# A change to a kernel

A Trainium2 kernel in raw Bass. Each change is traced through the code before it is run; then its result is given, and at the end why.

## The inputs

From the reference program:

~~~python
kernel_name = 'mk_gnn_resnorm_d4_gnn_r8_f2c5f4'
~~~

The reference program's inputs, by name, type and shape:

~~~text
x: float32 [12500, 64]
src: int32 [200000]
dst: int32 [200000]
edge_attr_64: float32 [200000, 64]
edge_type_8: int32 [200000]
edge_weight: float32 [200000]
L0_gnn_W_self: float32 [64, 64]
L0_gnn_W_neigh: float32 [64, 64]
L0_gnn_bias: float32 [64]
L1_gnn_W1: float32 [64, 64]
L1_gnn_b1: float32 [64]
L1_gnn_W2: float32 [64, 64]
L1_gnn_b2: float32 [64]
L2_gnn_W: float32 [64, 128]
L2_gnn_b: float32 [64]
L2_gnn_gamma: float32 [64]
L2_gnn_beta: float32 [64]
L3_gnn_W_self: float32 [64, 64]
L3_gnn_b_self: float32 [64]
L3_gnn_W: float32 [8, 64, 64]
L3_gnn_att_src: float32 [8, 64]
L3_gnn_att_dst: float32 [8, 64]
L3_gnn_bias: float32 [8, 64]
~~~

## The kernel

This version passes the check below. Parts that the changes do not touch are left out, as marked.

~~~python
import concourse.bass as bass
from concourse import mybir
from contextlib import ExitStack
N, E, D, R = 12500, 200000, 64, 8
P, S = 128, 8
GE = P * S
G = -(-E // GE)
EP = G * GE
Q = 4
IT = G // Q
W = 128
NW = -(-N // W)
NP = NW * W
FW = 32
BT = 7
NB = NW // BT
BC = BT * W
# ... lines 18 to 20 left out
HROW = 72
T = EP // P
SG = G // 2
# ... lines 24 to 26 left out
H = 64
# ... lines 28 to 37 left out
WEIGHTS = [("ws65", (65, 64)), ("wn", (64, 64)), ("w1", (64, 64)), ("b1", (64, 1)), ("w2b", (65, 64)),
# ... lines 39 to 41 left out
def program(nc, x, src_p, dst_p, type_p, weight_p, dst_f, type_f, dst_c, dst_w, type_w, edge_attr, weights, out):
# ... lines 43 to 46 left out
    rel_d = dram("rel_d", (NP * R, HROW))
    he_d = dram("he_d", (G, P, S * HROW))
# ... lines 49 to 51 left out
    with ExitStack() as ctx:
        sb = lambda n, s, d=f32: ctx.enter_context(nc.sbuf_tensor(n, s, d))
        ps = lambda n, s: ctx.enter_context(nc.psum_tensor(n, s, f32))
        sem = lambda n: ctx.enter_context(nc.semaphore(n))
        ident, iota = sb("ident", [128, 128]), sb("iota", [128, W])
# ... lines 57 to 66 stand in the diff
        ea = sb("ea", [P, Q, S, D])
        msg = sb("msg", [P, 2, S, HROW])
        oh = sb("oh", [P, 2, S, W])
        dstf, edge_w, typef = [sb(n, [P, G + 1, S]) for n in ("dstf", "edge_w", "typef")]
        trip, trip_s = sb("trip", [128, T * 3]), sb("trip_s", [128, T * 3])
        drow, oht = sb("drow", [128, 2, GE], i16), sb("oht", [128, S * W], bf16)
        toh, sel, sel2 = sb("toh", [P, 2, S, R]), sb("sel", [P, S, 2, 3 * R]), sb("sel2", [P, S, 2])
        own_rel, own_group = sb("own_rel", [CR, 1]), sb("own_group", [CR, CH])
        rec = sb("rec", [P, S * CH])
        sum_t = sb("sum_t", [128, NP + W - FW])
        deg = sb("deg", [128, NW])
        dtab = sb("dtab", [128, NW, 2 * R])
        win = sb("win", [1, 3, G + 1], i32)
        falls, falls_i = sb("falls", [P, 2]), sb("falls_i", [1, 1], i32)
        ones_col = sb("ones_col", [128, 1])
# ... lines 82 to 88 stand in the diff
            for n in shape:
                size *= n
            flat, names = buf[:, at:at + size], "abc"[:len(shape)]
            return flat.rearrange(f"p ({' '.join(names)}) -> p {' '.join(names)}", **dict(zip(names, shape)))
        xd = part_of(work, 0, 2, BT, D + 1)
        ya, yb = part_of(work, 910, BT, D), part_of(work, 1358, BT, D)
        yo, stage = part_of(work, 1806, 2, BT, D), part_of(work, 2702, 2, BC)
        r1, r2 = sb("r1", [128, BT]), sb("r2", [128, BT])
        sd, self_w = sb("sd", [128, BT, 2 * R]), sb("self_w", [128, BT, R])
        bn, bnm = sb("bn", [D, 25, 6]), sb("bnm", [D, 6])
# ... lines 99 to 108 left out
        hst = sum_t[:, 0:2 * BT * R * HROW].rearrange("p (u t r c) -> p u t r c", u=2, t=BT, r=R)
# ... lines 110 to 132 left out
        p_sum, p_tr = p_all[:, 0:2, :], p_all[:, 2:4, :]
        p_a, p_b = ps("p_a", [128, 2, 512]), ps("p_b", [128, 2, 512])
# ... lines 135 to 140 stand in the diff
        s_prep, s_patch, s_sdw = sem("s_prep"), sem("s_patch"), sem("s_sdw")
        s_key, s_keyst, s_zero = sem("s_key"), sem("s_keyst"), sem("s_zero")
# ... lines 143 to 147 left out
        s_held = [sem(f"s_held{u}") for u in range(2)]
        s_pre, s_msg = sem("s_pre"), sem("s_msg")
# ... lines 150 to 156 stand in the diff
        s_leaky = sem("s_leaky")
        s_gap, s_exp, s_parts, s_back = sem("s_gap"), sem("s_exp"), sem("s_parts"), sem("s_back")
# ... lines 159 to 163 left out
        NS = 6
        s_tail = sem("s_tail")
        s_xs = [sem(f"s_xs{u}") for u in range(2)]
        s_xfree = [sem(f"s_xfree{n}") for n in range(NS)]
        s_tr = {n: sem(f"s_tr{n}") for n in (0, 1, 2, 4, 5)}
        s_stage = {n: sem(f"s_stage{n}") for n in (0, 1, 2, 4, 5)}
        s_mid = {n: sem(f"s_mid{n}") for n in (1, 2, 3, 5)}
        s_act = {n: sem(f"s_act{n}") for n in (1, 2, 3, 4)}
        s_mm = [sem(f"s_mm{n}") for n in range(NS)]
        s_sqrt_in, s_sqrt = sem("s_sqrt_in"), sem("s_sqrt")
        roots_upto = {0: 0, 1: 2 * NB, 3: 3 * NB, 5: 4 * NB}
        s_y = {n: sem(f"s_y{n}") for n in (0, 1, 3, 4, 5)}
        s_yst = [sem(f"s_yst{u}") for u in range(2)]
# ... lines 177 to 184 stand in the diff
        s_turn = sem("s_turn")
        block = ctx.enter_context(nc.Block())
        class Chain:
# ... lines 188 to 192 left out
            def add(self, ins):
                ins.then_inc(self.s, 1)
                self.n += 1
            def wait(self):
                self.eng.wait_ge(self.s, self.n)
            def __call__(self, ins):
                self.add(ins)
                self.wait()
        def wait_reg(eng, s, v):
            eng.wait_ge(s, v)
            eng.sem_inc(s_turn, 1)
# ... lines 204 to 228 left out
        def two_step(eng, first, second):
            def snap(v):
                return v if isinstance(v, int) else eng.snap(v)
            first(0, 0, 0)
            with eng.Fori(0, NI - 1) as it:
                first(it, 1, snap(it * 2 + 1))
                second(it, 0, snap(it * 2))
                first(snap(it + 1), 0, snap(it * 2 + 2))
                second(it, 1, snap(it * 2 + 1))
# ... lines 238 to 243 stand in the diff
            return buf[:, bass.ds(g, 1), :].rearrange("p a s -> p (a s)")
        def bc(ap, *shape):
            return ap.to_broadcast(list(shape))
        def by_tile(ap, width):
            return bc(ap.unsqueeze(2), P, S, width)
        def nodes(b, width=BC, at=0):
            return bass.ds(b * BC + at, width)
        X = [x, x1_d, x2_d, x2_d, x3_d, x3_d]
        Y = {0: x1_d, 1: x2_d, 3: x3_d, 5: out}
        NI = NB // 2
        stored = {0: 0, 1: 1, 3: 2, 4: 3, 5: 4}
        @block.sync
        def _(sp):
# ... lines 257 to 261 left out
                sp.dma_start(idx[:, q, :], src_p[:, q, :]).then_inc(s_idx[q], 16)
            sp.dma_start(src_i, src_p.rearrange(flat)).then_inc(s_load[3], 16)
# ... lines 264 to 276 stand in the diff
                wait_reg(sp, s_free[q], it + (2 + IT * n))
                sp.dma_start(idx[:, q, :], source[:, bass.ds(it * Q + (Q + q), 1), :]
# ... lines 279 to 283 left out
            def dense_io(n):
                r0 = (NB - 1) * BC
                def load(u, b):
                    sp.dma_start(xs[:, u, :, :], rows(X[n], b)).then_inc(s_xs[u], 16)
                def load_last():
# ... lines 289 to 293 left out
                    sp.dma_start(xs[:, 1, 0:TAIL_TILES, :], x[r0:r0 + TAIL_TILES * W, :]
                                 .rearrange("(t p) d -> p t d", p=W)).then_inc(s_xs[1], 16)
                def store(u, it, b):
                    if n in Y:
                        sp.dma_start(rows(Y[n], b), yo[:, u, :, :]).then_inc(s_yst[u], 16)
                    elif n == 4:
                        sp.dma_start(rel_d[bass.ds(b * BC * R, BC * R), :]
                                     .rearrange("(t p r) c -> p t (r c)", p=W, r=R),
                                     hst[:, u, :, :, :].rearrange("p t r c -> p t (r c)")).then_inc(s_yst[u], 16)
# ... lines 303 to 309 left out
                def give(u, it, b, last=False):
                    if n == 2:
                        return
                    wait = wait_reg if not isinstance(b, int) else (lambda e, s, v: e.wait_ge(s, v))
                    wait(sp, s_y[n], b + 1)
                    if n == 4:
                        wait(sp, s_act[n], b + 1)
# ... lines 317 to 320 left out
                    wait(sp, s_yst[u], it * 16 + 16 * (1 + NI * stored[n]))
                    sp.sem_inc(s_yfree[n], 1)
                used, credit = (s_tr[4], 0) if n == 4 else (s_xfree[n], 2)
                if n:
                    sp.wait_ge(s_xfree[n - 1], NB + 2)
# ... lines 326 to 335 left out
                sp.wait_ge(used, NB - 2 + credit)
# ... lines 337 to 402 left out
            with sp.If(out_of_order(sp)):
                sp.wait_ge(s_sum[4], 1)
# ... lines 405 to 438 left out
        def _(pool):
            nc.gpsimd.memset(ident[:, :], 0.0).then_inc(s_const, 1)
# ... lines 441 to 444 left out
            nc.gpsimd.iota(iota[:, :], pattern=[[1, W]], base=0, channel_multiplier=0, **exact).then_inc(s_const, 1)
# ... lines 446 to 469 left out
            with pool.Fori(0, NI) as it:
                for u in range(2):
                    wait_reg(pool, s_self, it * 2 + (u + 1))
                    width = R * D // 2
# ... lines 474 to 481 left out
        def _(act):
            def square_root(n, b, k, per):
                wait_reg(act, s_sqrt_in, b * per + (roots_upto[n] + k + 1))
                if k == per - 1:
                    nc.scalar.activation(r2[:, :], r2[:, :], ACT.Sqrt, bias=eps_col[:, 0:1], scale=1.0 / D)\
                        .then_inc(s_sqrt, 1)
                else:
                    nc.scalar.activation(r1[:, :], r1[:, :], ACT.Sqrt).then_inc(s_sqrt, 1)
            act.wait_ge(s_vconst, 2)
            act.wait_ge(s_sum[0], 1)
            def stage_in(n, width):
# ... lines 493 to 501 stand in the diff
                def take(it, u, b):
                    for k in range(per):
                        square_root(n, b, k, per)
                return take
            two_step(act, stage_in(0, D + 2), roots(0, 2))
# ... lines 507 to 519 left out
            with act.Fori(0, NI) as it:
                for u in range(2):
                    b = act.snap(it * 2 + u)
                    wait_reg(act, s_mm[2], b + 1)
                    wait_reg(act, s_tr[2], b + 3)
                    nc.scalar.activation(stage[0:D + 1, u, :], p_tr_flat[0:D + 1, 0:BC], ACT.Copy)\
                        .then_inc(s_stage[2], 1)
# ... lines 527 to 529 left out
            def scale_shift(it, u, b):
                wait_reg(act, s_mid[3], b + 1)
                nc.scalar.activation(stage[0:D, u, :], sum_t[0:D, nodes(b)], ACT.Identity,
                                     bias=bnm[:, 4:5], scale=bnm[:, 3:4]).then_inc(s_act[3], 1)
            two_step(act, scale_shift, roots(3, 1))
# ... lines 535 to 551 stand in the diff
            below, above = dtab_v[1][0:64, :, :], dtab_v[1][64:128, 0:NW - 1, :]
            act.dma_start(below, dtab[64:128, :, :]).then_inc(s_shifted, 16)
            act.dma_start(above, dtab[0:64, 1:NW, :]).then_inc(s_shifted, 16)
            act.wait_ge(s_zero, 2)
            def free_slot(it, i):
                wait_for(act, s_scan_copy, it * BODY + (i + 1))
                wait_for(act, s_hest[i % Q], it * (16 * BODY // Q) + 16 * (i // Q + 1))
                act.sem_inc(s_free[i % Q], 1)
            def landed(it, i):
# ... lines 561 to 564 left out
                nc.scalar.activation(score[0:P, bass.ds(t + 1, 1), 0, :].rearrange("p a s -> p (a s)"),
                                     gat[:, q, :, D], ACT.Copy).then_inc(s_scan_copy, 1)
# ... lines 567 to 603 left out
            with act.If(out_of_order(act)):
                act.wait_ge(s_again_exp, 1)
                nc.scalar.activation(any_den, any_self, ACT.Exp).then_inc(s_exp, 1)
                for k in range(2):
                    with act.Fori(0, G) as g:
                        _, cnt, cum = group_windows(act, 1, g)
# ... lines 610 to 613 left out
            act.wait_ge(s_sum[5], 1)
            two_step(act, stage_in(5, HROW), roots(5, 1))
        @block.tensor
        def _(pe):
            pe.wait_ge(s_const, 2)
            pe.wait_ge(s_cols, 1)
            for c in range(6):
                for a in range(2):
                    at, bank = (c % 2) * G + a * SG, p_b[0:1, 0, :] if c > 3 else p_a[0:1, c // 2, :]
# ... lines 623 to 629 stand in the diff
            ins.then_inc(s_sdw, 1)
            pe.wait_ge(s_falls, 1)
            nc.tensor.matmul(p_b[0:1, 1, 0:P], falls[:, 0:1], ident[0:P, 0:P], start=True, stop=True).then_inc(s_rows, 1)
            pe.wait_ge(s_win, 1)
            pe.wait_ge(s_patch, 64)
            def sum_pass(n, width, ready, lhs):
                with pe.Fori(0, IT) as it:
                    for q in range(Q):
                        _, cnt, cum = group_windows(pe, 0, it * Q + q)
                        ready(it, q)
                        with pe.Fori(0, cnt) as k:
                            for s in range(S):
                                if s % (S // 2) == 0:
                                    pe.wait_ge(s_oh[n][s // (S // 2)], cum + k + 1)
                                ins = nc.tensor.matmul(p_sum[0:width, 0, 0:W], lhs(q, s), oh[:, 0, s, :],
                                                       start=(s == 0), stop=(s == S - 1))
                            ins.then_inc(s_agg[n], 1)
            def transposes(n, width, src):
                for t in range(BT):
                    ins = nc.tensor.transpose(p_tr[0:width, t // 4, (t % 4) * W:(t % 4 + 1) * W], src(t), ident[:, :])
                ins.then_inc(s_tr[n], 1)
            def tile(buf, u, t, k):
                return buf[0:k, u, t * W:(t + 1) * W]
            sum_pass(0, D + 2, lambda it, q: wait_reg(pe, s_msg, it * Q + (q + 1)), lambda q, s: msg[:, q % 2, s, 0:D + 2])
            def turn_rows(n):
                def take(it, u, b):
                    wait_reg(pe, s_xs[u], it * 16 + 16 * (1 + NI * n))
# ... lines 657 to 662 stand in the diff
                for t in range(BT):
                    nc.tensor.matmul(p_a[:, u, t * D:(t + 1) * D], tile(xt, u, t, D + 1), wt["ws65"][:, :],
                                     start=True, stop=True)
                    ins = nc.tensor.matmul(p_b[:, u, t * 66:(t + 1) * 66], tile(stage, u, t, 66), wn66[:, :],
                                           start=True, stop=True)
                ins.then_inc(s_mm[0], 1)
            with pe.Fori(0, NI) as it:
                for u in range(2):
                    b = pe.snap(it * 2 + u)
                    turn_rows(0)(it, u, b)
                    products0(it, u, b)
            sum_pass(1, D, lambda it, q: wait_reg(pe, s_msg, it * Q + (G + q + 1)), lambda q, s: msg[:, q % 2, s, 0:D])
            def layer1(it, u, b):
                wait_reg(pe, s_xs[u], it * 16 + 16 * (1 + NI * 1))
                wait_reg(pe, s_stage[1], b + 1)
                transposes(1, D, lambda t: xs[:, u, t, :])
                wait_reg(pe, s_stage[1], b + 2)
                wait_reg(pe, s_xfree[1], b + 1)
# ... lines 681 to 684 left out
            def layer2(it, u, b):
# ... lines 686 to 689 left out
                ins.then_inc(s_mm[1], 1)
# ... lines 691 to 697 left out
            pe.wait_ge(s_sum[2], 1)
            with pe.Fori(0, NI) as it:
                for u in range(2):
                    b = pe.snap(it * 2 + u)
                    wait_reg(pe, s_act[2], b + 1)
                    wait_reg(pe, s_stage[2], b + 1)
                    transposes(2, D + 1, lambda t: xd[:, u, t, :])
                    wait_reg(pe, s_stage[2], b + 2)
                    wait_reg(pe, s_mid[2], b + 1)
                    for h, bank in ((0, p_a), (1, p_b)):
                        nc.tensor.matmul(bank[0:D, u, 0:HB], wd65[:, :], stage[0:D + 1, u, h * HB:(h + 1) * HB],
                                         start=True, stop=False)
                        ins = nc.tensor.matmul(bank[0:D, u, 0:HB], wj66[:, :], sum_t[0:D + 2, nodes(b, HB, h * HB)],
                                               start=False, stop=True)
                    ins.then_inc(s_mm[2], 1)
            with pe.Fori(0, NI) as it:
                for u in range(2):
                    b = pe.snap(it * 2 + u)
                    wait_reg(pe, s_mid[3], b + 3)
                    wait_reg(pe, s_xfree[3], b + 1)
                    for t in range(BT):
                        ins = nc.tensor.transpose(p_b[:, u, t * D:(t + 1) * D], tile(xt, u, t, D), ident[0:D, 0:D])
# ... lines 720 to 738 stand in the diff
                    wait_reg(pe, s_oh[3][0], cum + k + 1)
                    w = within(first + k * 2, 2 * NW - 1)
                    table = dtab3.rearrange("p w v c k r -> p (w v) (c k r)")[:, bass.ds(w, 1), :]
                    table = table.rearrange("p a e -> p (a e)")
                    for s in range(S):
                        ins = nc.tensor.matmul(p_sum[:, 0, s * 6 * R:(s + 1) * 6 * R], oht_tile[:, :, s], table,
                                               start=True, stop=True)
                    ins.then_inc(s_agg[3], 1)
            def aggregate(a, u):
                wait_for(pe, s_msg, a + (2 * G + 1))
                wait_for(pe, s_more, a + 1)
                for s in range(S):
                    ins = nc.tensor.matmul(p_b[0:HROW, 0, 0:W], msg[:, u, s, :], oh[:, u, s, :],
# ... lines 752 to 756 left out
            def lay_scores(k):
# ... lines 758 to 760 left out
                width = H // S
# ... lines 762 to 771 left out
            def back(buf, o):
                part = buf[:, H:H + GE].rearrange("q (p s) -> q p s", s=S)
# ... lines 774 to 797 left out
            with pe.If(out_of_order(pe)):
                with pe.Fori(0, G) as g:
                    for h in range(2):
                        wait_reg(pe, s_any_acc, g * 2 + (h + 1))
                        nc.tensor.matmul(p_a[0:1, 0, 0:HE], ones_col[:, :], any_alpha, start=True, stop=True)\
                            .then_inc(s_any_sum, 1)
                sum_pass(5, HROW, lambda it, q: wait_reg(pe, s_msg, it * Q + (3 * G + q + 1)),
# ... lines 805 to 826 stand in the diff
            vec = nc.vector
            for q in range(Q):
                dve.sem_inc(s_free[q], 1)
            for group, credit in ((s_xfree, 2), (s_mm, 2), (s_stage.values(), 1), (s_yfree.values(), 2)):
                for s in group:
# ... lines 832 to 840 stand in the diff
            vec.memset(msg[:, :, :, D + 1], 1.0).then_inc(s_vconst, 1)
            vec.memset(xs[:, :, :, :], 0.0).then_inc(s_vconst, 1)
# ... lines 843 to 847 left out
            for table, shift in ((0, 5), (1, 7), (2, 6)):
# ... lines 849 to 851 left out
                ch(vec.scalar_tensor_tensor(out=steps, in0=wcols[:, 2 * table, :], scalar=-float(1 << shift),
                                            in1=ends_g[:, 1, :], op0=ALU.mult, op1=ALU.add))
# ... lines 854 to 863 left out
            ch(vec.tensor_copy(wrows[:, 4:6, :], p_b[0:1, 0, 0:2 * G].rearrange("a (c g) -> a c g", c=2)))
            for table in range(3):
# ... lines 866 to 868 left out
                ch(vec.tensor_tensor_scan(before, wones[:, :], upto_g, 0.0, ALU.mult, ALU.add))
# ... lines 870 to 872 left out
                ch.wait()
                ch(vec.tensor_single_scalar(wint[:, 0, :], wint[:, 0, :], 7, op=ALU.logical_shift_left))
                ch(vec.tensor_single_scalar(wint[:, 2, :], wint[:, 2, :], 16, op=ALU.logical_shift_left))
                ch(vec.tensor_tensor(wint[:, 0, :], wint[:, 0, :], wint[:, 1, :], ALU.bitwise_or))
# ... lines 877 to 893 stand in the diff
            ch.add(vec.tensor_copy(typef[:, 0:G, :].rearrange("p g s -> p (g s)"), type_i))
            ch.add(vec.scalar_tensor_tensor(out=src_i, in0=src_i, scalar=float(R), in1=type_i, op0=ALU.mult, op1=ALU.add))
            ch.add(vec.tensor_copy(dst16, dstn_i[:, 0:T]))
            ch.add(vec.memset(ones_col[:, :], 1.0))
            ch.add(vec.tensor_reduce(out=own_group[:, :], in_=ident[0:CR, 0:CR].rearrange("p (g r) -> p g r", r=R),
# ... lines 899 to 901 left out
            ch(vec.tensor_tensor(places, ident[0:CR, 0:CR].rearrange("p (g r) -> p g r", r=R),
                                 bc(rel_col[0:CR, :].unsqueeze(1), CR, CH, R), ALU.mult))
# ... lines 904 to 919 left out
            def half_one_hot(u, g, at, h):
                cut = slice(h * S // 2, (h + 1) * S // 2)
                dst = of_group(dstf, g)[:, cut]
                return vec.scalar_tensor_tensor(
                    out=oh[:, u, cut, :], in0=bc(dst.unsqueeze(2), P, S // 2, W), scalar=fine_col[0:P, bass.ds(at, 1)],
                    in1=bc(numbers.unsqueeze(1), P, S // 2, W), op0=ALU.subtract, op1=ALU.is_equal)
            def sum_windows(n, width, g, first, cnt, cum):
                with dve.Fori(0, cnt) as k:
                    at = dve.snap(within(first + k * (W // FW), (NP - 1) // FW))
                    for h in range(2):
# ... lines 930 to 936 stand in the diff
                ch(vec.memset(sum_t[0:max(width, D + 2), :], 0.0))
                with dve.Fori(0, IT) as it:
                    for q in range(Q):
# ... lines 940 to 942 left out
                        sum_windows(n, width, g, first, cnt, cum)
                        if done:
                            done(q)
                vec.memset(r1[:, :], 0.0).then_inc(s_sum[4 if n == 5 else n], 1)
# ... lines 947 to 967 left out
            def bank(p, u, width):
                return p[:, u, 0:BT * width].rearrange("p (t d) -> p t d", t=BT)
            dve.wait_ge(s_load[2], 16)
            sum_pass(0, D + 2, weighted)
            with dve.Fori(0, NI) as it:
                for u in range(2):
                    b = dve.snap(it * 2 + u)
                    ch.start()
                    wait_reg(dve, s_mm[0], b + 3)
                    own, nb = bank(p_a, u, D), bank(p_b, u, D + 2)
# ... lines 978 to 989 left out
                    wait_reg(dve, s_xs[u], it * 16 + 16 * (1 + NI * 0))
                    ch(vec.tensor_tensor(ya[:, :, :], ya[:, :, :], xs[:, u, :, :], ALU.add))
                    dve.sem_inc(s_xfree[0], 1)
# ... lines 993 to 998 left out
            def add_sums(it, u, b):
                wait_reg(dve, s_tr[1], b + 1)
                vec.tensor_tensor(stage[0:D, u, :], p_tr_flat[0:D, 0:BC], sum_t[0:D, nodes(b)], ALU.add)\
                    .then_inc(s_stage[1], 1)
            def finish(n, p):
                def residual(it, u, b):
                    ch.start()
                    wait_reg(dve, s_mm[n], b + 3)
                    wait_reg(dve, s_xs[u], it * 16 + 16 * (1 + NI * n))
                    ch(vec.tensor_tensor(ya[:, :, :], bank(p, u, D), xs[:, u, :, :], ALU.add))
                    dve.sem_inc(s_xfree[n], 1)
# ... lines 1010 to 1015 left out
            def scale_rows(it, u, b):
                wait_reg(dve, s_xs[u], it * 16 + 16 * (1 + NI * 2))
                wait_reg(dve, s_tr[2], b + 1)
# ... lines 1019 to 1023 left out
                dve.sem_inc(s_xfree[2], 1)
            def keep_h(it, u, b):
                wait_reg(dve, s_mm[2], b + 3)
                vec.tensor_copy(sum_t[0:D, nodes(b, HB)], p_a[0:D, u, 0:HB])
                vec.tensor_copy(sum_t[0:D, nodes(b, HB, HB)], p_b[0:D, u, 0:HB]).then_inc(s_mid[2], 1)
            two_step(dve, scale_rows, keep_h)
            dve.wait_ge(s_mid[2], NB + 2)
# ... lines 1031 to 1033 left out
            ch.wait()
# ... lines 1035 to 1040 left out
            ch(vec.tensor_tensor(bnm[:, 4:5], wt["beta"][:, :], bnm[:, 4:5], ALU.subtract))
            dve.sem_inc(s_bnc, 1)
            def leaky(it, u, b):
                wait_reg(dve, s_act[3], b + 1)
                vec.scalar_tensor_tensor(out=xt[0:D, u, :], in0=stage[0:D, u, :], scalar=0.01,
                                         in1=stage[0:D, u, :], op0=ALU.mult, op1=ALU.max).then_inc(s_mid[3], 1)
            two_step(dve, leaky, finish(3, p_b))
            ch.start()
            dve.wait_ge(s_y[3], NB)
            for u in range(2):
                ch(vec.memset(hst[:, u, :, :, D + 1:HROW], 0.0))
            dve.sem_inc(s_zero, 1)
            with dve.Fori(0, NI) as it:
# ... lines 1054 to 1075 stand in the diff
            dve.sem_inc(s_shift, 1)
            for v in range(2):
# ... lines 1078 to 1080 left out
                for part in range(3):
                    ch(vec.tensor_copy(dtab3[:, :, v, :, part, :], table))
                    if part < 2:
                        ch(vec.tensor_tensor(table, table, dtab3[:, :, v, :, part, :], ALU.subtract))
# ... lines 1085 to 1089 left out
            def look(t, u, loaded, meanwhile):
# ... lines 1091 to 1094 left out
                wait_for(dve, s_scan_copy, t + 1)
                with dve.Fori(0, cnt) as k:
# ... lines 1097 to 1108 left out
                    part = score[0:P, bass.ds(t + 1, 1), :, :].rearrange("p a c s -> p s (a c)")
# ... lines 1110 to 1120 left out
            def add_sums(a, at):
                wait_for(dve, s_agg[4], a + 1)
                part = sum_t[0:HROW, bass.ds(at * FW, W)]
# ... lines 1124 to 1140 left out
            def own_scores(k):
                wait_for(dve, s_evict, k + 1)
                for at, n, bank in ((H, GE, p_tr_flat[0:CR, :]), (0, H, p_a[0:CR, 0, 0:H]), (H + GE, H, p_a[0:CR, 0, H:2 * H])):
                    part = edge_s[:, at:at + n].rearrange("q (p s) -> q s p", s=S)
                    ch.add(vec.scalar_tensor_tensor(out=part, in0=part, scalar=0.2, in1=bank.rearrange("q (s p) -> q s p", s=S),
                                                    op0=ALU.mult, op1=ALU.max))
                ch.wait()
# ... lines 1148 to 1176 left out
            def own_sums(k):
                wait_for(dve, s_exp, k * 2 + 2)
                ch(vec.tensor_tensor(near_dst[:, mid], near_dst[:, mid], self_s[:, mid], ALU.add))
                vec.scalar_tensor_tensor(out=near_dst[:, mid], in0=near_type_i[:, mid], scalar=own_rel[:, 0:1],
                                         in1=near_dst[:, mid], op0=ALU.is_equal, op1=ALU.mult).then_inc(s_parts, 1)
            def weights(k):
# ... lines 1183 to 1185 left out
                vec.tensor_tensor(edge_w[:, bass.ds(k * CH, CH), :], grouped(p_a[0:P, 1, 0:S * CH]), grouped(rec[:, :]),
                                  ALU.mult).then_inc(s_alpha, 1)
# ... lines 1188 to 1218 left out
            vec.memset(r1[:, :], 0.0).then_inc(s_sum[4], 1)
# ... lines 1220 to 1276 left out
            with dve.If(out_of_order(dve)):
# ... lines 1278 to 1291 left out
                dve.wait_ge(s_alphad, 48)
                sum_pass(5, HROW, again)
# ... lines 1294 to 1320 stand in the diff
                if step == 0:
# ... lines 1322 to 1325 left out
                elif step == 2:
                    ch(vec.scalar_tensor_tensor(out=ya[:, :, :], in0=rows5(r2), scalar=-1.0 / D, in1=ya[:, :, :],
                                                op0=ALU.mult, op1=ALU.add))
                elif step == 3:
                    ch(vec.tensor_tensor(yb[:, :, :], ya[:, :, :], ya[:, :, :], ALU.mult))
# ... lines 1331 to 1333 left out
                elif step == BT - 1:
# ... lines 1335 to 1337 left out
                    vec.tensor_tensor(yo[:, u, :, :], ya[:, :, :], rows5(r2), ALU.mult).then_inc(s_y[5], 1)
# ... lines 1339 to 1388 left out
~~~

## The check

Each version is built for the chip and then run in the instruction-level simulator with its race detector on. The run must end, and the outputs must be finite and agree with the reference within bounds. A version can fail by a data race, a semaphore race, a deadlock, NaN or inf, wrong values, a read of memory that it has not written, or a refusal by the build. The simulator fills memory that was never written with NaN and refuses most reads of bytes that still belong to an earlier tile. The race detector takes semaphore waits and drains, with what follows from them, as order. Queue order serves between TensorE's matmuls and transposes, except in the row-tile case below; on another engine it does not order a compute instruction's write after an earlier compute instruction's read, whatever the distance. It also counts as data races, when nothing orders them, two engines on one PSUM bank and 32-partition quadrant, reads included; two matmuls from different row tiles of one tiling mode into one bank and quadrant; and two Pool instructions in which different Q7 cores both read or both write the same 16 partitions, the cores being counted from each operand's start partition. A wait on an engine's compute instruction covers its earlier compute instructions. Most reads of SBUF or PSUM bytes last written under another tensor's name are refused, padding included.

## Change 1, to the kernel above

~~~diff
--- before.py
+++ after.py
@@ -57,10 +57,11 @@
         fine_col, node_col = sb("fine_col", [128, NP // FW]), sb("node_col", [128, NW])
         half_col = sb("half_col", [128, 2 * NW])
         rel_col = sb("rel_col", [128, R])
-        wt = {n: sb("w_" + n, list(s)) for n, s in WEIGHTS}
+        wt = {n: sb("w_" + n, [128 if n == "wcat" else s[0], s[1]]) for n, s in WEIGHTS}
         wn66, wj66 = sb("wn66", [D + 2, D + 2]), sb("wj66", [D + 2, D])
-        wd65, wself65 = sb("wd65", [65, D]), sb("wself65", [65, D])
-        sdw, brow = sb("sdw", [D, 2 * R]), sb("brow", [1, D])
+        wd65, wself2 = sb("wd65", [65, D]), sb("wself2", [2 * D, D])
+        sdw, brow = sb("sdw", [2 * D, 2 * R]), sb("brow", [1, HROW])
+        ident_b = sb("ident_b", [HROW + 1, HROW])
         eps_col, root_table = sb("eps_col", [128, 1]), sb("root_table", [128, NS_ROOTS])
         idx = sb("idx", [P, Q, S], i32)
         gat = sb("gat", [P, Q, S, HROW])
@@ -82,7 +83,7 @@
         ends_g, ends_i = sb("ends_g", [SG, 2, 2]), sb("ends_i", [SG, 4, 2], i32)
         wcols, wrows, wones = sb("wcols", [SG, 6, 2]), sb("wrows", [1, 8, G]), sb("wones", [1, G])
         wint = sb("wint", [1, 3, G], i32)
-        xs, xt = sb("xs", [128, 2, BT, D]), sb("xt", [65, 2, BC])
+        xs, xt = sb("xs", [128, 2, BT, D]), sb("xt", [128, 2, BC])
         work = sb("work", [128, 4 * LB])
         def part_of(buf, at, *shape):
             size = 1
@@ -135,6 +136,12 @@
         p_tr_flat = p_tr[:, :, :].rearrange("p a c -> p (a c)")
         cont = p_all[0:CR, 1:4, :].rearrange("p a c -> p (a c)")[:, 0:LB]
         numbers = p_b[0:P, 1, 512 - W:512]
+        turn_bank = {4: [p_tr[:, 0, :], p_tr[:, 1, :]], 5: [p_a[:, 0, :], p_b[:, 1, :]]}
+        h_bank = {4: [p_a[:, 0, :], p_a[:, 1, :], p_b[:, 0, :], p_b[:, 1, :]],
+                  5: [p_sum[:, 0, :], p_sum[:, 1, :], p_tr[:, 0, :], p_tr[:, 1, :]]}
+        sd_bank = [p_sum[:, k, 0:(BT + 1 - k) // 2 * 2 * R].rearrange("p (t c) -> p t c", c=2 * R) for k in range(2)]
+        y_bank = [p_a[:, 1, 0:4 * HROW].rearrange("p (t c) -> p t c", c=HROW),
+                  p_b[:, 0, 0:3 * HROW].rearrange("p (t c) -> p t c", c=HROW)]
         s_load = [sem(f"s_load{k}") for k in range(4)]
         s_wload, s_const, s_vconst = sem("s_wload"), sem("s_const"), sem("s_vconst")
         s_cols, s_rows, s_win = sem("s_cols"), sem("s_rows"), sem("s_win")
@@ -150,7 +157,7 @@
         s_oh = {n: [sem(f"s_oh{n}_{h}") for h in range(1 if n == 3 else 2)] for n in (0, 1, 2, 3, 5)}
         s_agg = [sem(f"s_agg{n}") for n in range(6)]
         s_sum = {n: sem(f"s_sum{n}") for n in (0, 1, 2, 4, 5)}
-        s_acc, s_scan_copy = sem("s_acc"), sem("s_scan_copy")
+        s_scan_copy = sem("s_scan_copy")
         s_drow = [sem(f"s_drow{u}") for u in range(2)]
         s_drused, s_shift, s_shifted = sem("s_drused"), sem("s_shift"), sem("s_shifted")
         s_near, s_scores, s_laid, s_evict = sem("s_near"), sem("s_scores"), sem("s_laid"), sem("s_evict")
@@ -177,8 +184,8 @@
         s_yfree = {n: sem(f"s_yfree{n}") for n in (0, 1, 3, 4, 5)}
         s_table = sem("s_table")
         s_bn, s_bnr, s_bnc = sem("s_bn"), sem("s_bnr"), sem("s_bnc")
-        s_h = [[sem(f"s_h{n}_{k}") for k in range(2)] for n in range(2)]
-        s_hc = [[sem(f"s_hc{n}_{k}") for k in range(2)] for n in range(2)]
+        s_h, s_hc = [[sem(f"{n}{k}") for k in range(4)] for n in ("s_h", "s_hc")]
+        s_sd = sem("s_sd")
         s_more = sem("s_more")
         s_self, s_selfsum = sem("s_self"), sem("s_selfsum")
         s_vch, s_pch = sem("s_vch"), sem("s_pch")
@@ -238,6 +245,14 @@
             first(NI - 1, 1, NB - 1)
             for u in range(2):
                 second(NI - 1, u, NB - 2 + u)
+        def half(t):
+            return slice(D * (t % 2), D * (t % 2) + D)
+        def turned_tile(u, t):
+            return xt[half(t), u, (t // 2) * W:(t // 2 + 1) * W]
+        def h_slot(n, t, b):
+            k = t // 2 % 2 * 2 + t % 2
+            per = 1 if k == 3 else 2
+            return k, b * per + (t // 4 + 1 + (NB * per if n == 5 else 0))
         def rows(table, b):
             return table[bass.ds(b * BC, BC), :].rearrange("(t p) d -> p t d", p=W)
         def of_group(buf, g):
@@ -264,13 +279,16 @@
             sp.dma_start(type_i, type_p.rearrange(flat)).then_inc(s_load[3], 16)
             sp.dma_start(dstn_i, dst_c).then_inc(s_load[3], 16)
             for name, _ in WEIGHTS:
-                sp.dma_start(wt[name][:, :], weights[name]).then_inc(s_wload, 16)
+                sp.dma_start(wt[name][0:weights[name].shape[0], :], weights[name]).then_inc(s_wload, 16)
+            sp.dma_start(wt["wcat"][D:2 * D, :], weights["wcat"]).then_inc(s_wload, 16)
+            for k in range(2):
+                sp.dma_start(wself2[half(k), :], weights["wself"]).then_inc(s_wload, 16)
             sp.wait_ge(s_prep, 1)
             sp.dma_start(wn66[0:D, 0:D], weights["wn"]).then_inc(s_patch, 16)
-            sp.dma_start(wself65[D:D + 1, :], brow[0:1, :]).then_inc(s_patch, 16)
-            sp.dma_start(wself65[0:D, :], weights["wself"]).then_inc(s_patch, 16)
+            sp.dma_start(ident_b[HROW:HROW + 1, :], brow[0:1, :]).then_inc(s_patch, 16)
             sp.dma_start(wd65[D:D + 1, :], weights["b2"]).then_inc(s_patch, 16)
             sp.wait_ge(s_key, 1)
+            sp.dma_start(sdw[D:2 * D, :], sdw[0:D, :]).then_inc(s_patch, 16)
             sp.dma_start(key_d[:, 0:G, :].rearrange(flat), src_i).then_inc(s_keyst, 16)
             sp.dma_start(dst16_d[0:EP].rearrange("(p t) -> p t", p=P), dst16).then_inc(s_keyst, 16)
             def refill(n, q, it, source):
@@ -493,9 +511,17 @@
                 def copies(it, u, b):
                     wait_reg(act, s_mm[n], b + 1)
                     nc.scalar.activation(stage[0:width, u, :], sum_t[0:width, nodes(b)], ACT.Copy)
+                    if n == 5:
+                        return take_turned(n, u, b)
                     wait_reg(act, s_tr[n], b + 1)
                     nc.scalar.activation(xt[0:D, u, :], p_tr_flat[0:D, 0:BC], ACT.Copy).then_inc(s_stage[n], 1)
                 return copies
+            def take_turned(n, u, b):
+                pairs = BT // 2 * W
+                wait_reg(act, s_tr[n], b + 1)
+                nc.scalar.activation(xt[:, u, 0:pairs], turn_bank[n][u][:, 0:pairs], ACT.Copy)
+                nc.scalar.activation(xt[0:D, u, pairs:pairs + W], turn_bank[n][u][0:D, pairs:pairs + W], ACT.Copy)\
+                    .then_inc(s_stage[n], 1)
             def roots(n, per):
                 at = list(roots_upto).index(n)
                 nc.scalar.activation(root_table[:, at:at + 1], eps_col[:, 0:1], ACT.Sqrt)
@@ -535,17 +561,15 @@
             act.wait_ge(s_zero, 1)
             def turned(it, u, b):
                 wait_reg(act, s_mm[4], b + 1)
-                wait_reg(act, s_tr[4], b + 1)
-                nc.scalar.activation(xt[0:D, u, :], p_tr_flat[0:D, 0:BC], ACT.Copy).then_inc(s_stage[4], 1)
+                take_turned(4, u, b)
             def even_tiles(it, u, b):
                 wait_reg(act, s_yfree[4], b + 1)
-                for t in range(u, BT, 2):
-                    m = (BT * u + t) // 2
-                    wait_reg(act, s_h[0][0], it * BT + (m + 1))
-                    nc.scalar.activation(hst[:, u, t, :, 0:D],
-                                         p_a[:, 0, :].rearrange("p (r d) -> p r d", r=R), ACT.Copy)\
-                        .then_inc(s_hc[0][0], 1)
-                wait_reg(act, s_hc[0][0], it * BT + (m + 2))
+                for t in range(0, BT, 2):
+                    k, count = h_slot(4, t, b)
+                    wait_reg(act, s_h[k], count)
+                    nc.scalar.activation(hst[:, u, t, :, 0:D], h_bank[4][k].rearrange("p (r d) -> p r d", r=R), ACT.Copy)\
+                        .then_inc(s_hc[k], 1)
+                wait_reg(act, s_hc[k], count + 1)
                 act.sem_inc(s_act[4], 1)
             two_step(act, turned, even_tiles)
             act.wait_ge(s_shift, 1)
@@ -623,7 +647,7 @@
                     ins = nc.tensor.matmul(bank[:, at:at + SG], wcols[:, c, a:a + 1], ident[0:SG, 0:SG],
                                            start=True, stop=True)
             ins.then_inc(s_rows, 1)
-            pe.wait_ge(s_wload, 16 * len(WEIGHTS))
+            pe.wait_ge(s_wload, 16 * (len(WEIGHTS) + 3))
             for r in range(R):
                 ins = nc.tensor.matmul(p_tr[0:D, 0, 2 * r:2 * r + 2], wt["wrt"][:, r * D:(r + 1) * D],
                                        wt["att"][:, 2 * r:2 * r + 2], start=True, stop=True)
@@ -657,6 +681,24 @@
                     wait_reg(pe, s_stage[n], b + 1)
                     transposes(n, D, lambda t: xs[:, u, t, :])
                 return take
+            def turn_pairs(n):
+                def take(it, u, b):
+                    wait_reg(pe, s_xs[u], it * 16 + 16 * (1 + NI * n))
+                    wait_reg(pe, s_stage[n], b + 1)
+                    for t in range(0, BT, 2):
+                        pair = xs[:, u, t:min(t + 2, BT), :].rearrange("p t d -> p (t d)")
+                        width = pair.shape[1]
+                        ins = nc.tensor.transpose(turn_bank[n][u][0:width, t // 2 * W:(t // 2 + 1) * W], pair, ident[:, :])
+                    ins.then_inc(s_tr[n], 1)
+                return take
+            def all_relations(n, u, b):
+                for t in range(BT):
+                    k, count = h_slot(n, t, b)
+                    wait_reg(pe, s_hc[k], count)
+                    nc.tensor.matmul(h_bank[n][k], turned_tile(u, t), wt["wcat"][half(t), :], start=True, stop=True)\
+                        .then_inc(s_h[k], 1)
+                wait_reg(pe, s_h[k], count)
+                pe.sem_inc(s_mm[n], 1)
             def products0(it, u, b):
                 wait_reg(pe, s_stage[0], b + 2)
                 wait_reg(pe, s_xfree[0], b + 1)
@@ -720,19 +762,13 @@
                     ins.then_inc(s_mm[3], 1)
             def products4(it, u, b):
                 wait_reg(pe, s_stage[4], b + 2)
-                wait_reg(pe, s_xfree[4], b + 1)
+                wait_reg(pe, s_xfree[4], b + 2)
                 for t in range(BT):
-                    nc.tensor.matmul(p_sum[:, u, t * 16:(t + 1) * 16], tile(xt, u, t, D), sdw[:, :],
-                                     start=True, stop=True)
-                for t in range(BT):
-                    k, m = (BT * u + t) % 2, (BT * u + t) // 2
-                    wait_reg(pe, s_hc[0][k], it * BT + (m + 1))
-                    ins = nc.tensor.matmul(p_a[:, k, :], tile(xt, u, t, D), wt["wcat"][:, :],
+                    ins = nc.tensor.matmul(sd_bank[t % 2][:, t // 2, :], turned_tile(u, t), sdw[half(t), :],
                                            start=True, stop=True)
-                    ins.then_inc(s_h[0][k], 1)
-                wait_reg(pe, s_h[0][k], it * BT + (m + 1))
-                pe.sem_inc(s_mm[4], 1)
-            two_step(pe, turn_rows(4), products4)
+                ins.then_inc(s_sd, 1)
+                all_relations(4, u, b)
+            two_step(pe, turn_pairs(4), products4)
             def look(t):
                 first, cnt, cum = group_windows(pe, 2, t)
                 with pe.Fori(0, cnt) as k:
@@ -805,22 +841,16 @@
                          lambda q, s: msg[:, q % 2, s, :])
             def products5(it, u, b):
                 wait_reg(pe, s_stage[5], b + 2)
-                wait_reg(pe, s_xfree[5], b + 1)
+                wait_reg(pe, s_xfree[5], b + 2)
                 for t in range(BT):
-                    nc.tensor.matmul(p_a[:, u, t * D:(t + 1) * D], tile(xt, u, t, D + 1), wself65[:, :],
-                                     start=True, stop=True)
-                    ins = nc.tensor.matmul(p_b[:, u, t * HROW:(t + 1) * HROW], tile(stage, u, t, HROW),
-                                           ident[0:HROW, 0:HROW], start=True, stop=True)
+                    nc.tensor.matmul(y_bank[t % 2][:, t // 2, :], tile(stage, u, t, HROW + 1), ident_b[:, :],
+                                     start=(t < 2), stop=False)
+                for t in range(BT):
+                    ins = nc.tensor.matmul(y_bank[t % 2][:, t // 2, 0:D], turned_tile(u, t), wself2[half(t), :],
+                                           start=False, stop=(t >= BT - 2))
                 ins.then_inc(s_mid[5], 1)
-                for t in range(BT):
-                    k, m = (BT * u + t) % 2, (BT * u + t) // 2
-                    wait_reg(pe, s_hc[1][k], it * BT + (m + 1))
-                    ins = nc.tensor.matmul(p_sum[:, k, :], tile(xt, u, t, D), wt["wcat"][:, :],
-                                           start=True, stop=True)
-                    ins.then_inc(s_h[1][k], 1)
-                wait_reg(pe, s_h[1][k], it * BT + (m + 1))
-                pe.sem_inc(s_mm[5], 1)
-            two_step(pe, turn_rows(5), products5)
+                all_relations(5, u, b)
+            two_step(pe, turn_pairs(5), products5)
         @block.vector
         def _(dve):
             ch = Chain(dve, s_vch)
@@ -832,9 +862,8 @@
                     dve.sem_inc(s, credit)
             for s in (s_tr[2], s_mid[2], s_mid[3]):
                 dve.sem_inc(s, 2)
-            for n in range(2):
-                for k in range(2):
-                    dve.sem_inc(s_hc[n][k], 1)
+            for k in range(4):
+                dve.sem_inc(s_hc[k], 1)
             vec.memset(eps_col[:, :], EPS_LN)
             vec.memset(wones[:, :], 1.0)
             vec.memset(xt[D:D + 1, :, :], 1.0)
@@ -877,17 +906,19 @@
                 ch(vec.tensor_tensor(win[:, table, 0:G], wint[:, 0, :], wint[:, 2, :], ALU.bitwise_or))
             dve.sem_inc(s_win, 1)
             dve.wait_ge(s_const, 7)
-            dve.wait_ge(s_wload, 16 * len(WEIGHTS))
+            dve.wait_ge(s_wload, 16 * (len(WEIGHTS) + 3))
             ch.add(vec.tensor_copy(wn66[:, :], ident[0:D + 2, 0:D + 2]))
             ch(vec.memset(wj66[:, :], 0.0))
             ch.add(vec.tensor_copy(wj66[0:D, :], wt["wj"][:, :]))
             ch.add(vec.tensor_tensor(wd65[0:D, :], wt["wi"][:, :], wt["wj"][:, :], ALU.subtract))
-            ch(vec.tensor_reduce(out=brow[0:1, :], in_=wt["rbias"][0:1, :].rearrange("a (r d) -> a d r", r=R),
+            ch.add(vec.tensor_copy(ident_b[:, :], ident[0:HROW + 1, 0:HROW]))
+            ch(vec.memset(brow[0:1, :], 0.0))
+            ch(vec.tensor_reduce(out=brow[0:1, 0:D], in_=wt["rbias"][0:1, :].rearrange("a (r d) -> a d r", r=R),
                                  op=ALU.add, axis=AX.X))
-            ch(vec.tensor_tensor(brow[0:1, :], brow[0:1, :], wt["bself"][0:1, :], ALU.add))
+            ch(vec.tensor_tensor(brow[0:1, 0:D], brow[0:1, 0:D], wt["bself"][0:1, :], ALU.add))
             dve.sem_inc(s_prep, 1)
             dve.wait_ge(s_sdw, 1)
-            ch(vec.tensor_copy(sdw[:, :].rearrange("d (c r) -> d c r", c=2),
+            ch(vec.tensor_copy(sdw[0:D, :].rearrange("d (c r) -> d c r", c=2),
                                p_tr[0:D, 0, 0:2 * R].rearrange("d (r c) -> d c r", c=2)))
             dve.wait_ge(s_load[3], 48)
             vec.memset(typef[:, G, :], 0.0)
@@ -930,7 +961,7 @@
                         half_one_hot(0, g, at, h).then_inc(s_oh[n][h], 1)
                     wait_reg(dve, s_agg[n], cum + k + 1)
                     part = sum_t[0:width, bass.ds(at * FW, W)]
-                    vec.tensor_tensor(part, part, p_sum[0:width, 0, 0:W], ALU.add).then_inc(s_acc, 1)
+                    vec.tensor_tensor(part, part, p_sum[0:width, 0, 0:W], ALU.add)
             def sum_pass(n, width, prepare, done=None):
                 ch.start()
                 ch.add(vec.tensor_copy(numbers, iota[0:P, :]))
@@ -1054,22 +1085,24 @@
                 for u in range(2):
                     b = dve.snap(it * 2 + u)
                     ch.start()
+                    wait_reg(dve, s_sd, b + 1)
+                    for k in range(2):
+                        ch.add(vec.tensor_copy(sd[:, k:BT:2, :], sd_bank[k]))
+                    ch.wait()
+                    dve.sem_inc(s_xfree[4], 1)
                     wait_reg(dve, s_yfree[4], b + 1)
-                    for t in range(1 - u, BT, 2):
-                        m = (BT * u + t) // 2
-                        wait_reg(dve, s_h[0][1], it * BT + (m + 1))
-                        vec.tensor_copy(hst[:, u, t, :, 0:D], p_a[:, 1, :].rearrange("p (r d) -> p r d", r=R))\
-                            .then_inc(s_hc[0][1], 1)
-                    wait_reg(dve, s_mm[4], b + 3)
-                    ch(vec.tensor_copy(sd[:, :, :], bank(p_sum, u, 2 * R)))
-                    dve.sem_inc(s_xfree[4], 1)
+                    for t in range(1, BT, 2):
+                        k, count = h_slot(4, t, b)
+                        wait_reg(dve, s_h[k], count)
+                        vec.tensor_copy(hst[:, u, t, :, 0:D], h_bank[4][k].rearrange("p (r d) -> p r d", r=R))\
+                            .then_inc(s_hc[k], 1)
                     table = dtab[:, bass.ds(b * BT, BT), :]
                     ch.add(vec.tensor_copy(hst[:, u, :, :, D], sd[:, :, 0:R]))
                     ch.add(vec.tensor_copy(table[:, :, 0:R], sd[:, :, R:2 * R]))
                     ch(vec.tensor_tensor(sd[:, :, 0:R], sd[:, :, 0:R], sd[:, :, R:2 * R], ALU.add))
                     ch(vec.scalar_tensor_tensor(out=table[:, :, R:2 * R], in0=sd[:, :, 0:R], scalar=0.2,
                                                 in1=sd[:, :, 0:R], op0=ALU.mult, op1=ALU.max))
-                    wait_reg(dve, s_hc[0][1], it * BT + (m + 2))
+                    wait_reg(dve, s_hc[k], count + 1)
                     dve.sem_inc(s_y[4], 1)
             ch.start()
             ch(vec.memset(dtab_v[1], 0.0))
@@ -1294,27 +1327,26 @@
                 dve.wait_ge(s_sum[4], 2)
             ch.start()
             dve.wait_ge(s_sum[4], 1)
-            vec.memset(r1[:, :], 0.0).then_inc(s_sum[5], 1)
+            vec.memset(stage[D:HROW + 1, :, :], 1.0).then_inc(s_sum[5], 1)
             def scale_self(it, u, b, behind=None):
                 ch.start()
                 wait_reg(dve, s_mid[5], b + 1)
-                own, nb = bank(p_a, u, D), bank(p_b, u, HROW)
-                ch.add(vec.tensor_scalar(self_w[:, :, :], nb[:, :, D:HROW], -1.0, 1.0, ALU.mult, ALU.add))
+                for k in range(2):
+                    ch.add(vec.tensor_scalar(self_w[:, k:BT:2, :], y_bank[k][:, :, D:HROW], -1.0, 1.0, ALU.mult, ALU.add))
                 wait_reg(dve, s_xs[u], it * 16 + 16 * (1 + NI * 5))
-                ch(vec.tensor_tensor(self_y[u], xs[:, u, :, :], own, ALU.add))
-                ch(vec.tensor_tensor(self_y[u], self_y[u], nb[:, :, 0:D], ALU.add))
+                for k in range(2):
+                    ch.add(vec.tensor_tensor(self_y[u][:, k:BT:2, :], xs[:, u, k:BT:2, :], y_bank[k][:, :, 0:D], ALU.add))
+                ch.wait()
                 dve.sem_inc(s_xfree[5], 1)
                 for t in range(BT):
-                    k, m = (BT * u + t) % 2, (BT * u + t) // 2
-                    wait_reg(dve, s_h[1][k], it * BT + (m + 1))
-                    vec.tensor_tensor(self_h[u][:, t, :, :], p_sum[:, k, :].rearrange("p (r d) -> p r d", r=R),
+                    k, count = h_slot(5, t, b)
+                    wait_reg(dve, s_h[k], count)
+                    vec.tensor_tensor(self_h[u][:, t, :, :], h_bank[5][k].rearrange("p (r d) -> p r d", r=R),
                                       bc(self_w[:, t, :].unsqueeze(2), 128, R, D), ALU.mult)\
-                        .then_inc(s_hc[1][k], 1)
+                        .then_inc(s_hc[k], 1)
                     if behind is not None:
                         finish5(t, 1 - u, behind)
-                for k in range(2):
-                    m = (BT * u + BT - 1 - (BT * u + BT - 1 + k) % 2) // 2
-                    wait_reg(dve, s_hc[1][k], it * BT + (m + 2))
+                wait_reg(dve, s_hc[k], count + 1)
                 dve.sem_inc(s_self, 1)
             def finish5(step, u, b):
                 rows5 = lambda r: bc(r[:, :].unsqueeze(2), 128, BT, D)
~~~

### Trace

1. The hunks in order.
- Weights: `wcat` gets 128 rows, `wself65` becomes `wself2` [128, 64], `sdw` gets 128 rows, `brow` gets 72 columns, and `ident_b` [73, 72] is new.
- `xt` goes from 65 to 128 partitions.
- New PSUM views: `turn_bank`, `h_bank`, `sd_bank`, `y_bank`.
- `s_acc` is removed. `s_h` and `s_hc` become four slots each, shared by phases 4 and 5. `s_sd` is new.
- Helpers: `half`, `turned_tile`, `h_slot`.
- SP: three more weight loads. Patches now fill `ident_b` row 72 and `sdw` rows 64-127.
- ACT: `take_turned`, and `even_tiles` on t = 0, 2, 4, 6.
- PE: `turn_pairs`, `all_relations`, `products4`, `products5`.
- DVE: credits, preparation, phase-4 eviction, `stage` memset, `scale_self`.

2. Weights. `s_wload` now receives `len(WEIGHTS)` + 1 + 2 loads, and the printed PE and DVE waits use `len(WEIGHTS) + 3`. `s_patch` gets wn66, ident_b, wd65 and sdw: 4 × 16 = 64, matching `pe.wait_ge(s_patch, 64)`. The `ident_b` copy is `ch.add`ed, and the next `ch(...)` waits for it before `s_prep`, so the DMA into row 72 is ordered. `brow` is zeroed, waited, then columns 0:64 are filled. Row 72 of `ident_b` is thus bias followed by eight zeros.

3. Can the `sdw` self-copy run early or close a cycle? SP issues it after `s_key`. DVE writes `sdw[0:D]` through `ch(...)`, which waits, before it computes `src_i`, which is stored behind `s_key`. The increment of `s_key` is in omitted lines. PE holds at `s_patch` until then. The DVE waits printed before that point are `s_sdw` and `s_load`, and `s_sdw` is incremented earlier on PE. No cycle is visible.

4. Space and shapes. `ident_b` adds 288 bytes per partition and `brow` adds 32. Taller tensors add nothing per partition. The total cannot be formed. Semaphores: one removed, one added, eight stay eight.

5. Removal of `s_acc`. Does the next window's add still see `sum_t`, and can PE overwrite `p_sum` early? The next `half_one_hot` follows the add on DVE and increments `s_oh`. PE waits for that and then increments `s_agg`, which DVE waits on. Both orders follow. The final memset on `s_sum` covers the last add.

6. Turned pairs. For t = 0, 2, 4 the pair is [128, 128] and goes to columns 0, 128, 256. t = 6 gives 64 rows at 384:512, within one bank. ACT copies 128 × 384 and then 64 × 128. `turned_tile(u, 5)` is `xt[64:128, u, 256:384]`, and `turned_tile(u, 6)` is rows 0:64, columns 384:512. Every byte read is written. `xt` row 64 loses its ones, but the printed phase-5 matmuls no longer use them.

7. Slots. t = 0..6 gives k = 0, 1, 2, 3, 0, 1, 2. In phase 4, b = 0 gives counts 1, 1, 1, 1, 2, 2, 2. For b = 7, k = 0 gives 15, 16 and k = 3 gives 8. For b = 13, k = 2 ends at 28 and k = 3 at 14. The credit of 1 makes `s_hc[k] >= count` mean count − 1 evictions. Phase 5 begins at 29 for k = 0..2 and 15 for k = 3, exactly credit plus the phase-4 evictions. ACT's last wait is `s_hc[2] >= 2b+3`; DVE's is `s_hc[1] >= 2b+3`.

8. Can increments from two engines on `s_hc[0]` race? ACT increments it in phase 4 and DVE in phase 5. DVE's first phase-5 increment follows `s_h[0] >= 29`, whose matmul PE issued after `s_hc[0] >= 29`. All ACT increments precede it. The start credit precedes ACT's first in the same way.

9. Phase 4 schedule. PE: turn 0, turn 1, products 0, turn 2, products 1. `turn(2)` waits `s_stage[4] >= 3`, so ACT has copied b = 0 and 1. ACT's `turned(2)` waits `s_mm[4] >= 3`, meaning products 0 is complete, so `xt[:,0]` is free. ACT has run `even_tiles(0)` before it. `sd_bank` is single-buffered: `s_xfree[4] >= b+2` means b evictions, as required. DVE waits `s_sd >= b+1`, evicts, then releases. `s_yfree` has credit 2. No cycle.

10. Banks in phase 4: turns in `p_tr`, sd in `p_sum`, h in `p_a` and `p_b`. ACT reads h banks 0 and 2, DVE reads 1 and 3. Earlier phase-3 DVE reads of `p_b` are ordered through `s_xfree[3] >= NB+2`, SP's load and `s_xs`.

11. Row tiles. Odd t contracts from partition 64, even t from 0. Do the two share a bank? `sd_bank[t % 2]`, `y_bank[t % 2]` and k, whose parity equals t's, keep them apart. In `y_bank[1]`, K = 73 from partition 0 precedes K = 64 from partition 64. The first spans the full array and the second is a 64-row tile, so they are not two tiles of one mode, and TensorE queue order serves. Lone increments on the last matmul are sound, since the Trainium skill's TensorE page says matmuls complete in program order.

12. Accumulation. In `y_bank[0]`, t = 0 has `start=True` and clears the bank's bits on all four quadrants. t = 2, 4, 6 have start False, find clear bits in fresh columns and overwrite. The second loop accumulates on columns 0:64 of each tile. `y_bank[1]` does the same from t = 1. The Trainium skill's PSUM page gives exactly this idiom for disjoint columns, and says `last_mm` has no effect. Columns 64:72 keep the aggregate weights, since the bias row adds zero there.

13. `stage` row 72. `vec.memset(stage[D:HROW + 1, :, :], 1.0)` starts at partition 64 and covers rows 64-72. ACT writes rows 0:72 after `s_sum[5]`, so row 72 stays one. Does the memset race with earlier users of `work`? DVE first waits `s_sum[4]` (2 in the branch), increments of its own later instructions, so its earlier reads are covered. ACT's printed exps are waited through `s_exp`. Some of the scratch views are in omitted lines.

14. Phase 5 turns write `p_a` bank 0 and `p_b` bank 1. `turn_pairs(5)` at b = 0 needs only `s_xs` and the credit on `s_stage[5]`. Is DVE's reading of `numbers` in `p_b` bank 1 finished? PE's final one-hot matmul consumes the last `oh`, produced by the last DVE instruction reading `numbers`; the aggregate's exact gate lines are partly omitted. DVE's `own_scores` read of `p_a` bank 0 precedes the weights that later messages need. `y_bank` and `h_bank[5]` are written only after `s_stage[5] >= b+2`, hence after `s_sum[5]`.

15. Phase 5 steady state. ACT reads `p_a` 0 or `p_b` 1, DVE reads `p_a` 1 and `p_b` 0, and h uses the four `p_all` banks: disjoint. `s_xfree[5] >= b+2` protects the single `y_bank`. DVE `ch.wait()` covers `self_w` before its use, and `s_hc[2] >= count+1` covers its last read before the next write. Strided slices have 4 and 3 tiles, matching 288 and 216 columns. DVE's `scale_self(1)` with `finish5` of b = 0 needs roots(0), which ACT reaches after copies(1). No cycle.

16. No fault follows from the printed lines. The riskiest access is the transpose into `p_b` bank 1 beside `numbers`, closed by PE's consumption of the last one-hot. Next is the `start=(t < 2)` accumulation, closed by the bit rule. What remains is SBUF space, omitted aliases and omitted waiters on `s_wload`. The forecast is a pass.

Verdict before the run: it passes the check (chance of passing: 80 in 100).

### Result

The version passed the check. It also gave the right result on a Trainium2 chip.

## Why change 1 passed

A near version failed with a semaphore race:

~~~text
SemaphoreRace: PE (I-7376) waits for semaphore $111 s_patch >= 48, which can be met by SP (I-82) (incremented it to 16), SP (I-83) (incremented it to 32), SP (I-84) (incremented it to 48) and also by SP (I-83) (incremented it to 32), SP (I-84) (incremented it to 48), SP (I-86) (incremented it to 64): on hardware the wait may pass after either.
~~~

From that version to this one:

~~~diff
--- before.py
+++ after.py
@@ -656,5 +656,5 @@
             nc.tensor.matmul(p_b[0:1, 1, 0:P], falls[:, 0:1], ident[0:P, 0:P], start=True, stop=True).then_inc(s_rows, 1)
             pe.wait_ge(s_win, 1)
-            pe.wait_ge(s_patch, 48)
+            pe.wait_ge(s_patch, 64)
             def sum_pass(n, width, ready, lhs):
                 with pe.Fori(0, IT) as it:
@@ -769,5 +769,4 @@
                 ins.then_inc(s_sd, 1)
                 all_relations(4, u, b)
-            pe.wait_ge(s_patch, 64)
             two_step(pe, turn_pairs(4), products4)
             def look(t):
@@ -846,8 +845,8 @@
                 for t in range(BT):
                     nc.tensor.matmul(y_bank[t % 2][:, t // 2, :], tile(stage, u, t, HROW + 1), ident_b[:, :],
-                                     start=True, stop=False)
+                                     start=(t < 2), stop=False)
                 for t in range(BT):
                     ins = nc.tensor.matmul(y_bank[t % 2][:, t // 2, 0:D], turned_tile(u, t), wself2[half(t), :],
-                                           start=False, stop=True)
+                                           start=False, stop=(t >= BT - 2))
                 ins.then_inc(s_mid[5], 1)
                 all_relations(5, u, b)
~~~

The easiest place to break is `s_patch`. SP issues four DMAs on it: into `wn66`, row `HROW` of `ident_b`, row `D` of `wd65`, and, after `sp.wait_ge(s_key, 1)`, `sdw[D:2 * D, :]`. Together they make 4 × 16 = 64, and `pe.wait_ge(s_patch, 64)` passes only when all have landed.

The near version waited for 48 first. The message says I-82, I-83, I-84 or I-83, I-84, I-86 can meet that; likely I-82 is the `wn66` load and I-86 the `sdw` copy. The Trainium skill's DMA page agrees: completion is not FIFO, and a partial count does not tell which bytes landed. That wait could then pass before the `wn66` patch has landed.

The second difference is `start=(t < 2)`. By the Trainium skill's PSUM page, each `start` clears the whole bank's written bits. With `start=True` on all seven tiles, the second loop would overwrite the first product for t = 0, 2, 4 and 1, 3; only t = 6 and 5 would add. That is not run: the near version's message reports only the race. Here one start per `y_bank` leaves fresh columns clear, so they are overwritten first and then added to.

The trace in hindsight. Step 2 decided the semaphore by counting 4 × 16 = 64, and step 12 decided the accumulation by the bit rule; both are real risks, though step 16 ranked the `numbers` bank above them.

Step 3 is false in "The DVE waits printed before that point are `s_sdw` and `s_load`": `dve.wait_ge(s_const, 7)` and `dve.wait_ge(s_wload, 16 * (len(WEIGHTS) + 3))` are printed there too. Neither needs `s_patch`, so its conclusion stands.

Steps 3, 13 and 14 rested partly on left-out lines, as did the space total in step 4. The pass settles, for this checker, the fit, the missing deadlock and the absence of a reported race on `work` and `numbers`.

To carry over. When a change adds or moves a DMA on a shared semaphore, check that each wait asks for the full total of all DMAs that may be in flight, except those whose increments are ordered after the wait or after the increments that it counts; when several column groups of one PSUM bank are open for accumulation at once, check that only the first matmul there has `start`.
